# A change to a kernel

A Trainium2 kernel in raw Bass. Each change is traced through the code before it is run; then its result is given, and at the end why.

## The inputs

From the reference program:

~~~python
kernel_name = 'mk_xattn_seq_d2_seqx_r2_0ebb34'
~~~

The reference program's inputs, by name, type and shape:

~~~text
x: float32 [4, 2048, 512]
ctx_1024: float32 [4, 77, 512]
L0_xattn_Wq: float32 [512, 512]
L0_xattn_Wk: float32 [512, 512]
L0_xattn_Wv: float32 [512, 512]
L0_xattn_gamma_x: float32 [512]
L0_xattn_beta_x: float32 [512]
L0_xattn_gamma_f: float32 [512]
L0_xattn_beta_f: float32 [512]
L1_xattn_W_qkv: float32 [1536, 512]
L1_xattn_b_qkv: float32 [1536]
L1_xattn_W_o: float32 [512, 512]
L1_xattn_b_o: float32 [512]
L1_xattn_ln_gamma: float32 [512]
L1_xattn_ln_beta: float32 [512]
~~~

## The kernel

This version passes the check below. Parts that the changes do not touch are left out, as marked.

~~~python
from contextlib import ExitStack
import numpy as np
import concourse.bass as bass
from concourse import mybir
F32 = mybir.dt.float32
F32R = mybir.dt.float32r
F16 = mybir.dt.float16
ALU = mybir.AluOpType
ACT = mybir.ActivationFunctionType
AX = mybir.AxisListType
P = 128
HI, LO = 0, 1
X0, X1 = 0, 1
class Order:
    def __init__(self, in_round, where, first, steady):
        self.in_round, self.where, self.first, self.steady = in_round, where, first, steady
    def done(self, kind, t, b):
        m = b + self.where[kind, t]
        if isinstance(m, int):
            return sum(len(self.in_round(i)) for i in range(self.first, m)) + self.in_round(m).index((kind, t)) + 1
        n = len(self.in_round(2))
        before = sum(len(self.in_round(i)) for i in range(self.first, 2))
        return m * n + (before - 2 * n + self.in_round(2).index((kind, t)) + 1)
    def before(self, kind, t, b):
        n = self.done(kind, t, b) - 1
        return None if isinstance(n, int) and n == 0 else n
def build(nc, x, ctx_in, ctxT_in, wq0, wk0, wv0, gx, bx, gf, bf, w1T, bq1, bk1, bv1, woT, bo, lng, lnb, out):
    B, T, D = x.shape
    C = ctx_in.shape[1]
    H = 16
    HD = D // H
    KC = D // P
    TILES = 4
    ROWS = TILES * P
    BLOCKS = B * T // ROWS
    PER_BATCH = T // ROWS
    UNITS = 2 * TILES
    GH = P // HD
    GK = GH * C
    UK = 2 * GK
    CH = -(-UK // P)
    UP = CH * P
    VW = HD + 1
    EPS = 1e-5
    SCALE = 1.0 / float(np.sqrt(np.float32(HD)))
    BC = B * C
    spans = []
    slot = 0
    for j in range(CH):
        a, b = P * j // C, min(-(-min(P * (j + 1), UK) // C), UK // C)
        spans.append((a, b, slot))
        slot += b - a
    SLOTS = slot
    RENEWALS = GH + 1
    plan = {(0, 0): ("cT2", "wo1"), (0, 1): ("xT3", "wo2"), (0, 2): ("cT3", "qb0"), (0, 3): (None, "wo3"),
            (0, 4): (None, "qb1"), (0, 5): (None, "qb2"), (0, 6): (None, "qb3"), (0, 7): ("zT0", "zT1"),
            (1, 0): ("zT2", "zT3"), (1, 1): (None, "qa0"), (1, 2): (None, "qa1"), (1, 3): ("cT0", "qa2"),
            (1, 4): (None, "wo0"), (1, 5): ("cT1", "qa3"), (1, 6): ("xT0", "xT1"), (1, 7): ("xT2", None)}
    where = {(kind, t): {"zT": -1, "qa": -1, "xT": t // 3, "qb": 1, "cT": 1 + t // 2, "wo": 1 + (t + 2) // 3}[kind]
             for kind in ("zT", "qa", "xT", "qb", "cT", "wo") for t in range(4)}
    FIRST, STEADY = -1, BLOCKS - 2
    def exists(b):
        return not isinstance(b, int) or 0 <= b < BLOCKS
    def item_at(m, layer, u, place):
        name = plan[layer, u][place]
        if name is None:
            return None
        kind, t = name[:-1], int(name[-1])
        b = m - where[kind, t]
        return (kind, t, b) if exists(b) else None
    def items_of_round(m):
        found = [item_at(m, layer, u, place) for layer in range(2) for u in range(UNITS) for place in range(2)]
        return [i[:2] for i in found if i]
    MISC = Order(items_of_round, where, FIRST, STEADY)
    SPLIT = Order(lambda m: [i for i in items_of_round(m) if i[0] != "wo"], where, FIRST, STEADY)
    def step_before(m, layer, u):
        return (m, layer, u - 1) if u else (m, 0, UNITS - 1) if layer else (m - 1, 1, UNITS - 1)
    def in_turned(kind, t, b):
        return isinstance(b, int) and (kind, t, b) in [("qa", 1, 0), ("qa", 3, 0), ("qa", 1, 1), ("qa", 3, 1)] + [
            ("wo", 2, BLOCKS - 2), ("wo", 3, BLOCKS - 2), ("qb", 2, BLOCKS - 1), ("wo", 2, BLOCKS - 1)]
    def last_in_bank(m, layer, u):
        turned_bank = in_turned(*item_at(m, layer, u, 1))
        while not isinstance(m, int) or m >= FIRST:
            m, layer, u = step_before(m, layer, u)
            if turned_bank and unit_at(m, layer, u):
                return None, unit_at(m, layer, u)
            item = item_at(m, layer, u, 1)
            if item and in_turned(*item) == turned_bank:
                return item, None
        return None, None
    def unit(layer, b, u):
        if layer == 0:
            return u + 1 if isinstance(b, int) and b == 0 else b * (2 * UNITS) + (u + 1 - UNITS)
        return b * (2 * UNITS) + (u + 1 + (UNITS if isinstance(b, int) and b == BLOCKS - 1 else 2 * UNITS))
    def unit_at(m, layer, u):
        if u < 0:
            at = (1, m - 2, u + UNITS) if layer == 0 else (0, m, u + UNITS)
        elif u < UNITS:
            at = (layer, m - layer, u)
        else:
            at = (1, m - 1, u - UNITS) if layer == 0 else (0, m + 1, u - UNITS)
        return at if exists(at[1]) else None
    def is_int(n, top):
        return isinstance(n, int) and n <= top
    ctx = ExitStack()
    with ctx:
        def sb(name, shape, dt=F32):
            return ctx.enter_context(nc.sbuf_tensor(name, shape, dt))
        def sem(name):
            return ctx.enter_context(nc.semaphore(name))
        scores = ctx.enter_context(nc.psum_tensor("scores", [P, 2, 2, 512], F32))
        turned = ctx.enter_context(nc.psum_tensor("turned", [P, 2, 512], F32))
        heads_out = ctx.enter_context(nc.psum_tensor("heads_out", [P, 512], F32))
        misc = ctx.enter_context(nc.psum_tensor("misc", [P, 512], F32))
        ident = sb("ident", [P, P])
        ones = sb("ones", [P, P])
# ... lines 117 to 131 left out
        xT = [sb(f"xT{i}", [P, KC, ROWS], F32R) for i in range(2)]
        cT = [sb(f"cT{i}", [P, KC, ROWS], F32R) for i in range(2)]
        staging = B * 2 * H * VW
        q_all = sb("q_all", [P, 2 * KC * ROWS + max(2 * KC * ROWS, staging)], F16)
# ... lines 136 to 139 left out
        probT = [[sb(f"probT{i}{s}", [P, UP], F16) for s in range(2)] for i in range(2)]
        top = sb("top", [P, 2, 8])
        rden = sb("rden", [P, 2, 8])
        stat = sb("stat", [P, TILES, 6])
# ... lines 144 to 158 left out
        s_misc = sem("misc_made")
        s_high = sem("high_taken")
        s_low = sem("low_taken")
        s_scores = sem("scores_made")
        s_top = sem("top_found")
        s_sub = sem("top_subtracted")
# ... lines 165 to 192 left out
        s_fsplit = sem("context_split")
        s_whigh = sem("weights_high")
        s_wlow = sem("weights_low")
        s_kvmade = sem("keys_values_made")
        s_kfull = sem("keys_full")
# ... lines 198 to 208 left out
        RAW = (0, 1, 0, 1, 0, 1, 1)
        wk, wv = cT, w_o
        fT = [[w_q1[i][:, :, 0:BC] for i in range(2)], [xT[i][:, :, 0:BC] for i in range(2)]]
        craw = xin
# ... lines 213 to 220 left out
        def wview(w):
            return w.rearrange("(k p) n -> p k n", p=P)
        w1v = [w1T[:, i * D:(i + 1) * D].rearrange("(k p) n -> p k n", p=P) for i in range(3)]
        jobs = [(w1v[1], None, wk), (w1v[2], None, wv), (wview(wk0), None, wk), (wview(wv0), None, wv),
                (wview(wq0), GX, w_q0), (w1v[0], None, w_q1), (wview(woT), None, w_o)]
        LAYERS = (1, 0)
        def key_bank(g):
            return scores[:, g // 2, g % 2, :]
        def value_bank(b):
            return (turned[:, 0, :], turned[:, 1, :], heads_out[:], misc[:])[b]
        def vnow(l, i, half, s, n):
            return v_now[l][:, i, half * SLOTS + s:half * SLOTS + s + n, :]
        block = ctx.enter_context(nc.Block())
        places = []
        for j, (a, b, s) in enumerate(spans):
            for h in range(a, b):
                lo, hi = max(h * C, P * j), min((h + 1) * C, P * (j + 1))
                places.append((h, s + h - a, lo - h * C, hi - h * C, lo - P * j))
        def bank_of(kind, t, b):
            u = next((u for (_, u), (at_a, _) in plan.items() if at_a == f"{kind}{t}"), None)
            if u is not None:
                return scores[:, (u + 1) % 2, 0, :]
            return turned[:, 1, :] if in_turned(kind, t, b) else misc[:]
        @block.sync
        def _(sp):
            def raw(n):
                earlier = [i for i in range(n) if RAW[i] == RAW[n]]
                if earlier:
                    sp.wait_ge(s_wlow, earlier[-1] + 1)
                sp.dma_start(w_raw[RAW[n]][:], jobs[n][0]).then_inc(s_wraw[RAW[n]], 16)
            sp.dma_start(craw[0:C, :, :], ctx_in.rearrange("b c d -> c b d")).then_inc(s_ctx, 16)
            raw(0)
# ... lines 253 to 260 left out
            raw(3)
            def place(q):
                sp.wait_ge(s_vhigh, B * (q + 1))
                sp.wait_ge(s_vlow, B * (q + 1))
                v = v_all[LAYERS[q]][:].rearrange("p b i (half s) v -> p (b i) half s v", half=2)
                src = vst.rearrange("p i (half h) v -> p i half h v", half=2)
                for h, s, a, b, p0 in places:
                    sp.dma_start(v[p0:p0 + b - a, :, :, s, :], src[a:b, :, :, h, :]).then_inc(s_place, 16)
            sp.wait_ge(s_clear, 9)
            raw(4)
            place(0)
            raw(5)
            place(1)
            for c, src in enumerate((bo, lng, lnb)):
                sp.dma_start(rows_bc[:, c, :], src.partition_broadcast(P)).then_inc(s_rows, 16)
            def load(b, t):
                if not exists(b):
                    return
                src = x_v[b * TILES + t] if isinstance(b, int) else x_v[bass.ds(b * TILES + t, 1)].squeeze(0)
                blocks = b * 16
                sp.wait_ge(s_xin[t], blocks)
                sp.wait_ge(s_z[t], blocks)
                sp.dma_start(xnew[:, t, :], src).then_inc(s_x[t], 16)
            def keep(b, t):
                if not exists(b):
                    return
                if exists(b - 1):
                    sp.wait_ge(s_x1, (b - 1) * TILES + (t + 1))
                else:
                    sp.wait_ge(s_cz, B)
                    sp.wait_ge(s_x[t], 16)
                sp.dma_start(xin[:, t, :], xnew[:, t, :]).then_inc(s_xin[t], 16)
            def store(b, t):
                if not exists(b):
                    return
                dst = out_v[b * TILES + t] if isinstance(b, int) else out_v[bass.ds(b * TILES + t, 1)].squeeze(0)
                sp.wait_ge(s_fin, b * (2 * TILES) + 2 * (t + 1))
                sp.dma_start(dst, zc[:, t, :]).then_inc(s_stored[t], 16)
            def round_(m):
                store(m - 2, 0)
                keep(m + 1, 0)
                store(m - 2, 1)
                store(m - 2, 2)
                load(m + 2, 0)
                keep(m + 1, 1)
                store(m - 2, 3)
                load(m + 2, 1)
                keep(m + 1, 2)
                load(m + 2, 2)
                keep(m + 1, 3)
                load(m + 2, 3)
# ... lines 312 to 319 left out
            for t in range(TILES):
                sp.wait_ge(s_stored[t], 16 * BLOCKS)
        @block.gpsimd
        def _(pool):
# ... lines 324 to 331 left out
            def norm_steps(mean, var, r, sh, signal, before):
                n, w = var.shape
                pool.tensor_tensor(r, var, eps[0:n, 0:w], ALU.add).then_inc(signal, 1)
                pool.wait_ge(signal, before + 1)
                pool.tensor_tensor(r, r, minus_half[0:n, 0:w], ALU.pow).then_inc(signal, 1)
                pool.wait_ge(signal, before + 2)
                pool.tensor_tensor(sh, mean, r, ALU.mult).then_inc(signal, 1)
                pool.wait_ge(signal, before + 3)
                pool.tensor_tensor(sh, zero[0:n, 0:w], sh, ALU.subtract).then_inc(signal, 1)
# ... lines 341 to 351 left out
            def norm_columns(stats, r, sh, t, signal, before):
                norm_steps(stats[:, t, 0:1], stats[:, t, 1:2], r[:, t:t + 1], sh[:, t:t + 1], signal, before)
            def x_columns(b, t):
                if exists(b):
                    pool.wait_ge(s_stat, b * (2 * TILES) + 2 * (t + 1))
                    norm_columns(mv, rstd, shift, t, s_rs, b * (4 * TILES) + 4 * t)
            def last_columns(b, t):
                if exists(b):
                    pool.wait_ge(s_stat2, b * (2 * TILES) + 2 * (t + 1))
                    norm_columns(mv2, rstd2, shift2, t, s_rs2, b * (4 * TILES) + 4 * t)
            def add_x(b, t):
                if exists(b):
                    pool.wait_ge(s_xin[t], b * 16 + 16)
                    pool.wait_ge(s_norm, unit(0, b, 2 * t + 1))
                    pool.tensor_tensor(x1[:, t, :], x1[:, t, :], xin[:, t, :], ALU.add).then_inc(s_x1, 1)
            def bias_x1(b, t):
                if not exists(b):
                    return
                if isinstance(b, int) and b == 0:
                    pool.wait_ge(s_rows, 16 * 4)
                    pool.wait_ge(s_wlow, len(jobs))
                pool.wait_ge(s_x1, b * TILES + (t + 1))
                if exists(b - 1):
                    pool.wait_ge(s_low, MISC.done("wo", t, b - 1))
                pool.tensor_tensor(x1b[:, t, :], x1[:, t, :], rows_bc[:, 0, :], ALU.add).then_inc(s_x1b, 1)
            def finish(b, t):
                if not exists(b):
                    return
                n = b * (2 * TILES) + 2 * t
                r = zc[:, t, :]
                pool.wait_ge(s_applied, b * TILES + (t + 1))
                pool.tensor_tensor(r, r, rows_bc[:, 1, :], ALU.mult).then_inc(s_fin, 1)
                pool.wait_ge(s_fin, n + 1)
                pool.tensor_tensor(r, r, rows_bc[:, 2, :], ALU.add).then_inc(s_fin, 1)
            def round_(m):
                if is_int(m, 0):
                    for t in range(3):
                        x_columns(m + 1, t)
                bias_x1(m - 1, 1)
                bias_x1(m - 1, 2)
                last_columns(m - 2, 1)
                add_x(m, 0)
                last_columns(m - 2, 2)
                finish(m - 2, 1)
                bias_x1(m - 1, 3)
                last_columns(m - 2, 3)
                finish(m - 2, 2)
                add_x(m, 1)
                x_columns(m + 1, 3)
                finish(m - 2, 3)
                add_x(m, 2)
                add_x(m, 3)
                if not is_int(m, -1):
                    for t in range(3):
                        x_columns(m + 2, t)
                bias_x1(m, 0)
                last_columns(m - 1, 0)
                finish(m - 1, 0)
            for m in range(FIRST, 2):
                round_(m)
            with pool.Fori(2, STEADY) as m:
                round_(m)
            for m in range(STEADY, BLOCKS + 2):
                round_(m)
        def project(pe, dst, w, act, g, midway=lambda: None):
            n = 0
            for k in range(KC):
                if k == KC // 2:
                    midway()
                for a, b in ((HI, HI), (HI, LO), (LO, HI)):
                    mm = pe.matmul(dst, w[a][:, k, g * P:(g + 1) * P], act[b][:, k, :],
                                   start=(n == 0), stop=(n == 3 * KC - 1))
                    n += 1
            return mm
        @block.tensor
        def _(pe):
# ... lines 428 to 452 left out
                                           start=(n == 0), stop=(n == 3 * KC - 1))
                            n += 1
                    mm.then_inc(s_kvmade, 1)
            pe.wait_ge(s_kfull, 2 * KC)
            def query_bias(g):
                if g == 0:
                    pe.wait_ge(s_cols, 16 * 6)
                    pe.wait_ge(s_wraw[0], 16 * 3)
                for k in range(KC):
                    mm = pe.matmul(key_bank(1)[:, g:g + 1], w_raw[0][:, k, g * P:(g + 1) * P], cols[:, BX, k:k + 1],
                                   start=(k == 0), stop=(k == KC - 1))
                mm.then_inc(s_bias0, 1)
            turned_from = {"zT": zc, "xT": x1, "cT": zc}
            projections = {"qa": (w_q0, xT), "qb": (w_q1, xT)}
            def do_misc(m, layer, u, place, midway=lambda: None):
                item = item_at(m, layer, u, place)
                if item is None or item[0] in turned_from:
                    midway()
                if item is None:
                    return
                kind, t, b = item
                bank = bank_of(kind, t, b)
                if place == 1:
                    last, unit_before = last_in_bank(m, layer, u)
                    if last:
                        pe.wait_ge(s_low, MISC.done(*last))
                    elif unit_before:
                        pe.wait_ge(s_plow, 2 * unit(*unit_before))
                    elif isinstance(m, int) and m == -1:
                        pe.wait_ge(s_vfull, 2 * B)
                elif unit_at(m, layer, u + 1):
                    pe.wait_ge(s_sub, unit(*unit_at(m, layer, u + 1)))
                made_from = {("qa", 0): ("zT", 3), ("qb", 0): ("xT", 3)}
                if kind == "wo":
                    pe.wait_ge(s_low, MISC.done("cT", t, b))
                elif kind == "qa" and isinstance(b, int) and b == 0 and t == 0:
                    pe.wait_ge(s_wlow, 5)
                if (kind, t) in made_from:
                    pe.wait_ge(s_low, MISC.done(*made_from[kind, t], b))
                if kind in turned_from:
                    src = turned_from[kind]
                    if kind == "zT":
                        pe.wait_ge(s_z[t], b * 16 + 16)
                    elif kind == "xT":
                        pe.wait_ge(s_x1, b * TILES + (t + 1))
                    else:
                        pe.wait_ge(s_norm, unit(1, b, 2 * t + 1))
                    for k in range(KC):
                        mm = pe.transpose(bank[:, k * P:(k + 1) * P], src[:, t, k * P:(k + 1) * P], ident[:])
                elif kind in projections:
                    if isinstance(b, int) and b == 0 and t == 0 and kind == "qb":
                        pe.wait_ge(s_wlow, 6)
                    w, act = projections[kind]
                    mm = project(pe, bank, w, act, t, midway)
                else:
                    if isinstance(b, int) and b == 0 and t == 0:
                        pe.wait_ge(s_wlow, 7)
                    n = 0
                    for k in range(KC):
                        if k == KC // 2:
                            midway()
                        for i, j in ((HI, HI), (HI, LO), (LO, HI)):
                            mm = pe.matmul(bank, cT[i][:, k, t * P:(t + 1) * P], w_o[j][:, k, :],
                                           start=(n == 0), stop=(n == 3 * KC - 1))
                            n += 1
                mm.then_inc(s_misc, 1)
            def make_scores(layer, b, u, in_bank):
                t, half = u // 2, u % 2
                n = unit(layer, b, u)
                if u < 2:
                    pe.wait_ge(s_low, MISC.done("qb" if layer else "qa", 2 * u + 1, b))
                    if u == 0:
                        pe.wait_ge(s_kv[layer], b * RENEWALS + GH)
                if not is_int(n, 2):
                    pe.wait_ge(s_sub, n - 2)
                q = qT[layer]
                if in_bank:
                    pe.wait_ge(s_low, MISC.done(*in_bank))
                for g in range(2):
                    for r, (i, j) in enumerate(((HI, HI), (HI, LO), (LO, HI))):
                        mm = pe.matmul(scores[:, half, g, 0:GK], q[i][:, 2 * half + g, t * P:(t + 1) * P],
                                       k_now[layer][:, j, 2 * half + g, :], start=(r == 0), stop=(r == 2))
                mm.then_inc(s_scores, 1)
            def turn_prob(layer, b, u):
                n = unit(layer, b, u)
                pe.wait_ge(s_exp, n)
                if not is_int(n, 1):
                    pe.wait_ge(s_plow, 2 * n - 2)
                for c in range(CH):
                    mm = pe.transpose(turned[:, c // 3, c % 3 * P:(c % 3 + 1) * P],
                                      prob[u % 2][:, c * P:(c + 1) * P], ident[:])
                    if c in (2, CH - 1):
                        mm.then_inc(s_turned, 1)
            def weigh_values(layer, b, u):
                n = unit(layer, b, u)
                if not is_int(n, 1):
                    pe.wait_ge(s_norm, n - 1)
                if u == 0:
                    pe.wait_ge(s_kv[layer], b * RENEWALS + RENEWALS)
                half, y = u % 2, heads_out
                pt = probT
                for c, (h0, h1, s) in enumerate(spans):
                    if c in (0, 3):
                        pe.wait_ge(s_plow, 2 * n - (1 if c == 0 else 0))
                    for i, j in ((HI, HI), (HI, LO), (LO, HI)):
                        mm = pe.matmul(y[:, h0 * VW:h1 * VW], pt[i][u % 2][:, c * P:(c + 1) * P],
                                       vnow(layer, j, half, s, h1 - h0),
                                       start=(c == 0 and i == HI and j == HI),
                                       stop=(c == CH - 1 and i == LO), skip_group_check=True)
                mm.then_inc(s_pv, 1)
            def round_(m):
                for layer in range(2):
                    for u in range(UNITS):
                        now, last, after_next = (unit_at(m, layer, u + i) for i in (0, -1, 2))
                        if now:
                            turn_prob(*now)
                        if last:
                            weigh_values(*last)
                        if after_next:
                            make_scores(*after_next, item_at(*step_before(m, layer, u), 0))
                        do_misc(m, layer, u, 1, midway=lambda: do_misc(m, layer, u, 0))
                        if isinstance(m, int) and m == -1 and (layer, u) in ((0, 7), (1, 0)):
                            query_bias(2 * layer)
                            query_bias(2 * layer + 1)
            for m in range(FIRST, 2):
                round_(m)
            with pe.Fori(2, STEADY) as m:
                round_(m)
            for m in range(STEADY, BLOCKS + 2):
                round_(m)
        targets = {"zT": xT, "xT": xT, "cT": cT}
        def high_low(kind, t, b, i):
            if kind in targets:
                return targets[kind][i][:, :, t * P:(t + 1) * P], bank_of(kind, t, b).rearrange("p (k r) -> p k r", k=KC)
            return qT[0 if kind == "qa" else 1][i][:, t, :], bank_of(kind, t, b)
        bias_col = {"qa": BQ0, "qb": BQ}
        @block.scalar
        def _(act):
            def weights_high(n):
                _, scale, (high, _low) = jobs[n]
                raw = w_raw[RAW[n]]
                act.wait_ge(s_wraw[RAW[n]], 16 * RAW[:n + 1].count(RAW[n]))
                if n in (2, 3, 5, 6):
                    act.wait_ge(s_kvmade, {2: KC, 3: 2 * KC, 5: 4 * KC, 6: 4 * KC}[n])
                if scale is None:
                    act.activation(high[:], raw[:], ACT.Copy).then_inc(s_whigh, 1)
                    return
                act.wait_ge(s_cols, 16 * 6)
                for k in range(KC):
                    ins = act.activation(high[:, k, :], raw[:, k, :], ACT.Copy, scale=cols[:, scale, k:k + 1])
                ins.then_inc(s_whigh, 1)
            def key_high(q, g):
                act.wait_ge(s_kfull, KC * q + g + 1)
                act.activation(k_all[LAYERS[q]][:, :, HI, g, :], kf[g % 2].rearrange("p (b c) -> p b c", b=B),
                               ACT.Copy).then_inc(s_khigh, 1)
            def value_high(q, b):
                act.wait_ge(s_vfull, B * q + b + 1)
                if q and not b:
                    act.wait_ge(s_place, 16 * len(places))
                act.activation(vst[0:C, 2 * b + HI, :, 0:HD], vf[b % 2][0:C, :].rearrange("p (h d) -> p h d", h=H),
                               ACT.Copy).then_inc(s_vhigh, 1)
            weights_high(0)
            act.wait_ge(s_crs, 4)
            for b in range(B):
                act.activation(zc[0:C, b, :], craw[0:C, b, :], ACT.Identity, bias=shift[0:C, b:b + 1],
                               scale=rstd[0:C, b:b + 1]).then_inc(s_cz, 1)
            weights_high(1)
            for g in range(KC):
                key_high(0, g)
            weights_high(2)
            for b in range(B):
                value_high(0, b)
            weights_high(3)
            for g in range(KC):
                key_high(1, g)
            weights_high(4)
            for b in range(B):
                value_high(1, b)
            def take_high(item):
                if item is None or item[0] == "wo":
                    return
                kind, t, b = item
                act.wait_ge(s_misc, MISC.done(kind, t, b))
                if kind == "qa" and isinstance(b, int) and b == 0 and t == 0:
                    act.wait_ge(s_bq0, 1)
                dst, src = high_low(kind, t, b, HI)
                if kind in bias_col:
                    act.activation(dst, src, ACT.Identity, bias=cols[:, bias_col[kind], t:t + 1]).then_inc(s_high, 1)
                else:
                    act.activation(dst, src, ACT.Copy).then_inc(s_high, 1)
            def normalise(b, t):
                if not exists(b):
                    return
                if isinstance(b, int) and b == 0:
                    act.wait_ge(s_cturn, KC)
                elif isinstance(b, int) and b <= 2:
                    act.wait_ge(s_misc, MISC.done("zT", t, b - 1))
                else:
                    act.wait_ge(s_stored[t], 16 * (b - 2))
                act.wait_ge(s_rs, b * (4 * TILES) + 4 * (t + 1))
                act.activation(zc[:, t, :], xnew[:, t, :], ACT.Identity, bias=shift[:, t:t + 1],
                               scale=rstd[:, t:t + 1]).then_inc(s_z[t], 16)
            def apply_last(b, t):
                if not exists(b):
                    return
                act.wait_ge(s_rs2, b * (4 * TILES) + 4 * (t + 1))
                act.activation(zc[:, t, :], zc[:, t, :], ACT.Identity, bias=shift2[:, t:t + 1],
                               scale=rstd2[:, t:t + 1]).then_inc(s_applied, 1)
            def renew_kv(layer, b, part):
                if not exists(b):
                    return
                n = b // PER_BATCH
                if isinstance(b, int) and b == 0:
                    act.wait_ge(s_clear, 11)
                    act.wait_ge(s_klow, 2 * KC)
                    if part == GH:
                        act.wait_ge(s_place, 16 * len(places) * 2)
                elif part == 0:
                    act.wait_ge(s_scores, unit(layer, b - 1, UNITS - 1))
                elif part == GH:
                    act.wait_ge(s_pv, unit(layer, b - 1, UNITS - 1))
                a = k_all[layer] if part < GH else v_all[layer]
                src = a[:, n] if isinstance(n, int) else a[:, bass.ds(n, 1)].squeeze(1)
                if part < GH:
                    r = slice(part * HD, (part + 1) * HD)
                    act.activation(k_now[layer][r, :, :, part * C:(part + 1) * C], src[r], ACT.Copy)\
                       .then_inc(s_kv[layer], 1)
                else:
                    act.activation(v_now[layer][:], src, ACT.Copy).then_inc(s_kv[layer], 1)
            def exponent(layer, b, u):
                act.wait_ge(s_sub, unit(layer, b, u))
                p = prob[u % 2][:, 0:UK]
                act.activation(p, p, ACT.Exp).then_inc(s_exp, 1)
            def prob_high(layer, b, u):
                for part, (a, z) in enumerate(((0, 3 * P), (3 * P, UP))):
                    act.wait_ge(s_turned, 2 * unit(layer, b, u) - 1 + part)
                    act.activation(probT[HI][u % 2][:, a:z], turned[:, part, 0:z - a], ACT.Copy).then_inc(s_phigh, 1)
            def round_(m):
                for layer in range(2):
                    for u in range(UNITS):
                        now, ahead = (unit_at(m, layer, u + i) for i in (0, 1))
                        take_high(item_at(*step_before(m, layer, u), 1))
                        if now:
                            prob_high(*now)
                        if ahead:
                            exponent(*ahead)
                        early = (layer, u) in ((0, 7), (1, 0), (1, 6), (1, 7))
                        if early:
                            take_high(item_at(m, layer, u, 0))
                        if layer == 0 and u in (3, 4, 5):
                            apply_last(m - 2, u - 2)
                        if layer == 0 and u in (5, 6):
                            normalise(m + 1, u - 5)
                        if layer == 0 and u == 6:
                            normalise(m + 1, 2)
                        if layer == 0 and u == 7:
                            normalise(m + 1, 3)
                        if layer == 1 and u == 6:
                            apply_last(m - 1, 0)
                        if layer == 0:
                            for part in {0: (0,), 1: (1, 2), 2: (3,), 4: (4,)}.get(u, ()):
                                renew_kv(1, m - 1, part)
                        else:
                            for part in {0: (0,), 1: (1,), 2: (2, 3), 4: (4,)}.get(u, ()):
                                renew_kv(0, m + 1, part)
                        if not early:
                            take_high(item_at(m, layer, u, 0))
                        if layer == 1 and isinstance(m, int) and m == 0 and u in (0, 3):
                            weights_high(5 if u == 0 else 6)
            for m in range(FIRST, 2):
                round_(m)
            with act.Fori(2, STEADY) as m:
                round_(m)
            for m in range(STEADY, BLOCKS + 2):
                round_(m)
        @block.vector
        def _(dve):
            dve.wait_ge(s_ctx, 16)
            for b in range(B):
                dve.bn_stats(stat[0:C, b, :], craw[0:C, b, :]).then_inc(s_cstat, 1)
                dve.wait_ge(s_cstat, 2 * b + 1)
                dve.bn_aggr(mv[0:C, b, :], stat[0:C, b, :]).then_inc(s_cstat, 1)
            def split_context(q):
                high, low = fT[LAYERS[q]]
                dve.tensor_copy(high, fnT).then_inc(s_fsplit, 1)
                dve.wait_ge(s_fsplit, 2 * q + 1)
                dve.tensor_tensor(low, fnT, high.bitcast(F32), ALU.subtract).then_inc(s_fsplit, 1)
            def weights_low(n):
                _, scale, (high, low) = jobs[n]
                raw = w_raw[RAW[n]]
                dve.wait_ge(s_whigh, n + 1)
                if scale is None:
                    dve.tensor_tensor(low[:], raw[:], high[:].bitcast(F32), ALU.subtract).then_inc(s_wlow, 1)
                    return
                for k in range(KC):
                    ins = dve.scalar_tensor_tensor(low[:, k, :], raw[:, k, :], cols[:, scale, k:k + 1],
                                                   high[:, k, :].bitcast(F32), ALU.mult, ALU.subtract)
                ins.then_inc(s_wlow, 1)
            def key_full(q, g):
                n = KC * q + g + 1
                dve.wait_ge(s_kvmade, 2 * KC * q + g + 1)
                if n > 2:
                    dve.wait_ge(s_klow, n - 2)
                dve.tensor_scalar(kf[g % 2], key_bank(g)[:, 0:BC], SCALE, cols[:, BKS if LAYERS[q] else ZERO, g:g + 1],
                                  ALU.mult, ALU.add).then_inc(s_kfull, 1)
            def key_low(q, g):
                n = KC * q + g + 1
                dve.wait_ge(s_kfull, n)
                dve.wait_ge(s_khigh, n)
                k = k_all[LAYERS[q]]
                dve.tensor_tensor(k[:, :, LO, g, :], kf[g % 2].rearrange("p (b c) -> p b c", b=B), k[:, :, HI, g, :],
                                  ALU.subtract).then_inc(s_klow, 1)
            def value_full(q, b):
                n = B * q + b + 1
                dve.wait_ge(s_kvmade, 2 * KC * q + KC + b + 1)
                if n > 2:
                    dve.wait_ge(s_vlow, n - 2)
                if LAYERS[q]:
                    dve.wait_ge(s_rows, 16)
                    dve.tensor_tensor(vf[b % 2][0:C, :], value_bank(b)[0:C, :], bv_bc[0:C, :],
                                      ALU.add).then_inc(s_vfull, 1)
                else:
                    dve.tensor_copy(vf[b % 2][0:C, :], value_bank(b)[0:C, :]).then_inc(s_vfull, 1)
            def value_low(q, b):
                n = B * q + b + 1
                dve.wait_ge(s_vfull, n)
                dve.wait_ge(s_vhigh, n)
                dve.tensor_tensor(vst[0:C, 2 * b + LO, :, 0:HD], vf[b % 2][0:C, :].rearrange("p (h d) -> p h d", h=H),
                                  vst[0:C, 2 * b + HI, :, 0:HD], ALU.subtract).then_inc(s_vlow, 1)
            def split_all(q, full, low):
                full(q, 0)
                for i in range(1, 4):
                    full(q, i)
                    low(q, i - 1)
                low(q, 3)
            def x_stats(b, t):
                dve.wait_ge(s_x[t], b * 16 + 16)
                if exists(b - 1):
                    dve.wait_ge(s_z[t], b * 16)
                elif t == 0:
                    dve.wait_ge(s_cz, B)
                dve.bn_stats(stat[:, t, :], xnew[:, t, :]).then_inc(s_stat, 1)
            def x_aggr(b, t):
                dve.wait_ge(s_stat, b * (2 * TILES) + (2 * t + 1))
                dve.memset(idle_dve[:], 0.0)
                dve.bn_aggr(mv[:, t, :], stat[:, t, :]).then_inc(s_stat, 1)
            dve.wait_ge(s_ctxT, 16)
            split_context(0)
            dve.wait_ge(s_cols, 16 * 6)
            dve.tensor_scalar(cols[:, BKS, :], cols[:, BK, :], SCALE, None, ALU.mult).then_inc(s_bks, 1)
            dve.memset(cols[:, ZERO, :], 0.0).then_inc(s_bks, 1)
            dve.wait_ge(s_bks, 2)
# ... lines 805 to 823 left out
            def take_low(item):
# ... lines 825 to 827 left out
                if kind == "wo":
                    dve.wait_ge(s_misc, MISC.done(kind, t, b))
                    dve.wait_ge(s_x1b, b * TILES + (t + 1))
                    dve.tensor_tensor(zc[:, t, :], bank_of(kind, t, b), x1b[:, t, :], ALU.add).then_inc(s_low, 1)
                    return
                dve.wait_ge(s_high, SPLIT.done(kind, t, b))
                dst, src = high_low(kind, t, b, LO)
                high, _ = high_low(kind, t, b, HI)
                if kind in bias_col:
                    dve.scalar_tensor_tensor(dst, src, cols[:, bias_col[kind], t:t + 1], high, ALU.add,
                                             ALU.subtract).then_inc(s_low, 1)
                else:
                    dve.tensor_tensor(dst, src, high.bitcast(F32), ALU.subtract).then_inc(s_low, 1)
            def last_stats(b, t):
                dve.wait_ge(s_low, MISC.done("wo", t, b))
                dve.bn_stats(stat2[:, t, :], zc[:, t, :]).then_inc(s_stat2, 1)
            def last_aggr(b, t):
                dve.wait_ge(s_stat2, b * (2 * TILES) + (2 * t + 1))
                dve.memset(idle_dve[:], 0.0)
                dve.bn_aggr(mv2[:, t, :], stat2[:, t, :]).then_inc(s_stat2, 1)
            def seen_scores(u):
                return scores[:, u % 2, :, 0:GK].rearrange("p g (h c) -> p g h c", c=C), \
                    top[:, u % 2, :].rearrange("p (g h) -> p g h", g=2)
            def find_top(layer, b, u):
                s, mx = seen_scores(u)
                dve.wait_ge(s_scores, unit(layer, b, u))
                dve.tensor_reduce(mx, s, AX.X, ALU.max).then_inc(s_top, 1)
            def subtract_top(layer, b, u):
                n = unit(layer, b, u)
                s, mx = seen_scores(u)
                dve.wait_ge(s_top, n)
                if not is_int(n, 2):
                    dve.wait_ge(s_turned, 2 * n - 4)
                dve.tensor_tensor(prob[u % 2][:, 0:UK].rearrange("p (g h c) -> p g h c", g=2, c=C), s,
                                  mx.unsqueeze(3).to_broadcast([P, 2, GH, C]),
                                  ALU.subtract).then_inc(s_sub, 1)
            def prob_low(layer, b, u, part):
                a, z = ((0, 3 * P), (3 * P, UP))[part]
                dve.wait_ge(s_phigh, 2 * unit(layer, b, u) - 1 + part)
                dve.tensor_tensor(probT[LO][u % 2][:, a:z], turned[:, part, 0:z - a], probT[HI][u % 2][:, a:z],
                                  ALU.subtract).then_inc(s_plow, 1)
            y = heads_out[:, 0:8 * VW].rearrange("p (h v) -> p h v", v=VW)
            def invert(layer, b, u):
                dve.wait_ge(s_pv, unit(layer, b, u))
                dve.reciprocal(rden[:, u % 2, :], y[:, :, HD]).then_inc(s_rden, 1)
            def norm_heads(layer, b, u):
                t, half = u // 2, u % 2
                dve.wait_ge(s_rden, unit(layer, b, u))
                to = (x1, zc)[layer][:, t, half * (D // 2):(half + 1) * (D // 2)]
                if layer == 0 and exists(b - 1):
                    dve.wait_ge(s_x1b, (b - 1) * TILES + (t + 1))
                if layer == 1:
                    if exists(b + 2):
                        dve.wait_ge(s_misc, MISC.done("zT", t, b + 2))
                    else:
                        dve.wait_ge(s_stored[t], 16 * b)
                dve.tensor_tensor(to.rearrange("p (h d) -> p h d", d=HD), y[:, :, 0:HD],
                                  rden[:, u % 2, :].unsqueeze(2).to_broadcast([P, 8, HD]),
                                  ALU.mult).then_inc(s_norm, 1)
            def stats_at(m, layer, u):
                if isinstance(m, int) and m == 0 and layer == 0 and u < 3:
                    return x_stats, x_aggr, 1, u
                if layer == 0 and u in (2, 3, 4):
                    at = last_stats, last_aggr, m - 2, u - 1
                elif layer == 0 and u == 5:
                    at = x_stats, x_aggr, m + 1, 3
                elif layer == 1 and u in (1, 2, 4):
                    at = x_stats, x_aggr, m + 2, {1: 0, 2: 1, 4: 2}[u]
                elif layer == 1 and u == 5:
                    at = last_stats, last_aggr, m - 1, 0
                else:
                    return None
                if not exists(at[2]) or is_int(m, -1):
                    return None
                return at
            def round_(m):
                for layer in range(2):
                    for u in range(UNITS):
                        now, last, ahead = (unit_at(m, layer, u + i) for i in (0, -1, 1))
                        if ahead:
                            find_top(*ahead)
                        take_low(item_at(*step_before(m, layer, u), 0))
                        take_low(item_at(*step_before(m, layer, u), 1))
                        if ahead:
                            subtract_top(*ahead)
                        if now:
                            prob_low(*now, 0)
                        if last:
                            invert(*last)
                        if now:
                            prob_low(*now, 1)
                        stats = stats_at(m, layer, u)
                        if stats:
                            first_part, second_part, b, t = stats
                            first_part(b, t)
                        if last:
                            norm_heads(*last)
                        if stats:
                            second_part(b, t)
                        if isinstance(m, int) and m == -1 and layer == 1 and u == 0:
                            dve.wait_ge(s_bias0, KC)
                            dve.tensor_copy(cols[:, BQ0, :], key_bank(1)[:, 0:KC]).then_inc(s_bq0, 1)
                            dve.wait_ge(s_bq0, 1)
                        if layer == 1 and isinstance(m, int) and m == 0 and u in (0, 3):
                            weights_low(5 if u == 0 else 6)
            for m in range(FIRST, 2):
                round_(m)
            with dve.Fori(2, STEADY) as m:
                round_(m)
            for m in range(STEADY, BLOCKS + 2):
                round_(m)
_OUT = ((4, 2048, 512), "float32")
def kernel(x, ctx_1024, L0_xattn_Wq, L0_xattn_Wk, L0_xattn_Wv, L0_xattn_gamma_x, L0_xattn_beta_x,
           L0_xattn_gamma_f, L0_xattn_beta_f, L1_xattn_W_qkv, L1_xattn_b_qkv, L1_xattn_W_o, L1_xattn_b_o,
           L1_xattn_ln_gamma, L1_xattn_ln_beta):
    import concourse.bacc as bacc
    from concourse.bass_utils import run_bass_kernel_spmd
    def column(v):
        return np.ascontiguousarray(np.asarray(v).reshape(4, 128).T)
# ... lines 947 to 961 left out
    args = [nc.dram_tensor(n, a.shape, mybir.dt.from_np(a.dtype), kind="ExternalInput").ap()
            for n, a in arrays.items()]
    out = nc.dram_tensor("result", _OUT[0], F32, kind="ExternalOutput").ap()
    build(nc, *args, out)
    return run_bass_kernel_spmd(nc, [arrays], core_ids=[0]).results[0]["result"]
~~~

## The check

Each version is built for the chip and then run in the instruction-level simulator with its race detector on. The run must end, and the outputs must be finite and agree with the reference within bounds. A version can fail by a data race, a semaphore race, a deadlock, NaN or inf, wrong values, a read of memory that it has not written, or a refusal by the build. The simulator fills memory that was never written with NaN and refuses most reads of bytes that still belong to an earlier tile. The race detector takes semaphore waits and drains, with what follows from them, as order. Queue order serves between TensorE's matmuls and transposes, except in the row-tile case below; on another engine it does not order a compute instruction's write after an earlier compute instruction's read, whatever the distance. It also counts as data races, when nothing orders them, two engines on one PSUM bank and 32-partition quadrant, reads included; two matmuls from different row tiles of one tiling mode into one bank and quadrant; and two Pool instructions in which different Q7 cores both read or both write the same 16 partitions, the cores being counted from each operand's start partition. A wait on an engine's compute instruction covers its earlier compute instructions. Most reads of SBUF or PSUM bytes last written under another tensor's name are refused, padding included.

## Change 1, to the kernel above

~~~diff
--- before.py
+++ after.py
@@ -52,17 +52,27 @@
         slot += b - a
     SLOTS = slot
     RENEWALS = GH + 1
+    def is_int(n, top):
+        return isinstance(n, int) and n <= top
     plan = {(0, 0): ("cT2", "wo1"), (0, 1): ("xT3", "wo2"), (0, 2): ("cT3", "qb0"), (0, 3): (None, "wo3"),
             (0, 4): (None, "qb1"), (0, 5): (None, "qb2"), (0, 6): (None, "qb3"), (0, 7): ("zT0", "zT1"),
             (1, 0): ("zT2", "zT3"), (1, 1): (None, "qa0"), (1, 2): (None, "qa1"), (1, 3): ("cT0", "qa2"),
             (1, 4): (None, "wo0"), (1, 5): ("cT1", "qa3"), (1, 6): ("xT0", "xT1"), (1, 7): ("xT2", None)}
+    plan_0 = {(0, 2): (None, "zT0"), (0, 3): (None, "zT1"), (0, 4): (None, "zT2"), (0, 5): (None, "zT3"),
+              (0, 6): (None, "qa0"), (0, 7): (None, "qa1"), (1, 0): (None, "qa2"), (1, 1): (None, "qa3"),
+              (1, 2): ("xT0", "xT1"), (1, 3): ("xT2", None)}
+    plan_16 = {(0, 0): ("cT2", "wo1"), (0, 1): ("xT3", "cT3"), (0, 2): (None, "qb0"), (0, 3): (None, "qb1"),
+               (0, 4): (None, "qb2"), (0, 5): (None, "qb3"), (1, 0): (None, "wo2"), (1, 1): (None, "wo3"),
+               (1, 3): ("cT0", None), (1, 4): (None, "wo0"), (1, 5): ("cT1", None)}
+    def plan_of(m):
+        return plan_0 if isinstance(m, int) and m == 0 else plan_16 if isinstance(m, int) and m == BLOCKS else plan
     where = {(kind, t): {"zT": -1, "qa": -1, "xT": t // 3, "qb": 1, "cT": 1 + t // 2, "wo": 1 + (t + 2) // 3}[kind]
              for kind in ("zT", "qa", "xT", "qb", "cT", "wo") for t in range(4)}
     FIRST, STEADY = -1, BLOCKS - 2
     def exists(b):
         return not isinstance(b, int) or 0 <= b < BLOCKS
     def item_at(m, layer, u, place):
-        name = plan[layer, u][place]
+        name = plan_of(m).get((layer, u), (None, None))[place]
         if name is None:
             return None
         kind, t = name[:-1], int(name[-1])
@@ -75,9 +85,17 @@
     SPLIT = Order(lambda m: [i for i in items_of_round(m) if i[0] != "wo"], where, FIRST, STEADY)
     def step_before(m, layer, u):
         return (m, layer, u - 1) if u else (m, 0, UNITS - 1) if layer else (m - 1, 1, UNITS - 1)
+    def a_item_before(m, layer, u):
+        for _ in range(3):
+            m, layer, u = step_before(m, layer, u)
+            if item_at(m, layer, u, 0) or not isinstance(m, int):
+                return item_at(m, layer, u, 0)
+            m, layer, u = step_before(m, layer, u)
+        return None
     def in_turned(kind, t, b):
-        return isinstance(b, int) and (kind, t, b) in [("qa", 1, 0), ("qa", 3, 0), ("qa", 1, 1), ("qa", 3, 1)] + [
-            ("wo", 2, BLOCKS - 2), ("wo", 3, BLOCKS - 2), ("qb", 2, BLOCKS - 1), ("wo", 2, BLOCKS - 1)]
+        return isinstance(b, int) and (kind, t, b) in [
+            ("qa", 1, 0), ("qa", 3, 0), ("qa", 3, 1), ("cT", 3, BLOCKS - 2), ("qb", 1, BLOCKS - 1),
+            ("qb", 3, BLOCKS - 1), ("wo", 2, BLOCKS - 1)]
     def last_in_bank(m, layer, u):
         turned_bank = in_turned(*item_at(m, layer, u, 1))
         while not isinstance(m, int) or m >= FIRST:
@@ -100,8 +118,6 @@
         else:
             at = (1, m - 1, u - UNITS) if layer == 0 else (0, m + 1, u - UNITS)
         return at if exists(at[1]) else None
-    def is_int(n, top):
-        return isinstance(n, int) and n <= top
     ctx = ExitStack()
     with ctx:
         def sb(name, shape, dt=F32):
@@ -237,7 +253,8 @@
                 lo, hi = max(h * C, P * j), min((h + 1) * C, P * (j + 1))
                 places.append((h, s + h - a, lo - h * C, hi - h * C, lo - P * j))
         def bank_of(kind, t, b):
-            u = next((u for (_, u), (at_a, _) in plan.items() if at_a == f"{kind}{t}"), None)
+            steps = plan_of(b + where[kind, t]).items()
+            u = next((u for (_, u), (at_a, _) in steps if at_a == f"{kind}{t}"), None)
             if u is not None:
                 return scores[:, (u + 1) % 2, 0, :]
             return turned[:, 1, :] if in_turned(kind, t, b) else misc[:]
@@ -384,20 +401,27 @@
                 pool.wait_ge(s_fin, n + 1)
                 pool.tensor_tensor(r, r, rows_bc[:, 2, :], ALU.add).then_inc(s_fin, 1)
             def round_(m):
+                late = isinstance(m, int) and m == BLOCKS
                 if is_int(m, 0):
-                    for t in range(3):
+                    for t in range(TILES):
                         x_columns(m + 1, t)
                 bias_x1(m - 1, 1)
-                bias_x1(m - 1, 2)
+                if not late:
+                    bias_x1(m - 1, 2)
                 last_columns(m - 2, 1)
                 add_x(m, 0)
+                if late:
+                    finish(m - 2, 1)
+                    bias_x1(m - 1, 2)
                 last_columns(m - 2, 2)
-                finish(m - 2, 1)
+                if not late:
+                    finish(m - 2, 1)
                 bias_x1(m - 1, 3)
                 last_columns(m - 2, 3)
                 finish(m - 2, 2)
                 add_x(m, 1)
-                x_columns(m + 1, 3)
+                if not is_int(m, 0):
+                    x_columns(m + 1, 3)
                 finish(m - 2, 3)
                 add_x(m, 2)
                 add_x(m, 3)
@@ -462,6 +486,8 @@
                     mm = pe.matmul(key_bank(1)[:, g:g + 1], w_raw[0][:, k, g * P:(g + 1) * P], cols[:, BX, k:k + 1],
                                    start=(k == 0), stop=(k == KC - 1))
                 mm.then_inc(s_bias0, 1)
+            for g in range(KC):
+                query_bias(g)
             turned_from = {"zT": zc, "xT": x1, "cT": zc}
             projections = {"qa": (w_q0, xT), "qb": (w_q1, xT)}
             def do_misc(m, layer, u, place, midway=lambda: None):
@@ -482,6 +508,8 @@
                         pe.wait_ge(s_vfull, 2 * B)
                 elif unit_at(m, layer, u + 1):
                     pe.wait_ge(s_sub, unit(*unit_at(m, layer, u + 1)))
+                elif a_item_before(*step_before(m, layer, u)):
+                    pe.wait_ge(s_low, MISC.done(*a_item_before(*step_before(m, layer, u))))
                 made_from = {("qa", 0): ("zT", 3), ("qb", 0): ("xT", 3)}
                 if kind == "wo":
                     pe.wait_ge(s_low, MISC.done("cT", t, b))
@@ -569,11 +597,8 @@
                         if last:
                             weigh_values(*last)
                         if after_next:
-                            make_scores(*after_next, item_at(*step_before(m, layer, u), 0))
+                            make_scores(*after_next, a_item_before(m, layer, u))
                         do_misc(m, layer, u, 1, midway=lambda: do_misc(m, layer, u, 0))
-                        if isinstance(m, int) and m == -1 and (layer, u) in ((0, 7), (1, 0)):
-                            query_bias(2 * layer)
-                            query_bias(2 * layer + 1)
             for m in range(FIRST, 2):
                 round_(m)
             with pe.Fori(2, STEADY) as m:
@@ -696,17 +721,20 @@
                             prob_high(*now)
                         if ahead:
                             exponent(*ahead)
-                        early = (layer, u) in ((0, 7), (1, 0), (1, 6), (1, 7))
+                        at_b = item_at(m, layer, u, 1)
+                        early = at_b is None or at_b[0] in targets
                         if early:
                             take_high(item_at(m, layer, u, 0))
-                        if layer == 0 and u in (3, 4, 5):
+                        if isinstance(m, int) and m == BLOCKS and (layer, u) in ((0, 3), (1, 2), (1, 3)):
+                            apply_last(m - 2, 1 if layer == 0 else u)
+                        elif layer == 0 and u in (3, 4, 5) and not (isinstance(m, int) and m == BLOCKS):
                             apply_last(m - 2, u - 2)
-                        if layer == 0 and u in (5, 6):
-                            normalise(m + 1, u - 5)
-                        if layer == 0 and u == 6:
-                            normalise(m + 1, 2)
-                        if layer == 0 and u == 7:
-                            normalise(m + 1, 3)
+                        if isinstance(m, int) and m == 0:
+                            if layer == 0 and 1 <= u < 1 + TILES:
+                                normalise(1, u - 1)
+                        elif layer == 0 and u >= 5:
+                            for t in {5: (0,), 6: (1, 2), 7: (3,)}[u]:
+                                normalise(m + 1, t)
                         if layer == 1 and u == 6:
                             apply_last(m - 1, 0)
                         if layer == 0:
@@ -717,8 +745,8 @@
                                 renew_kv(0, m + 1, part)
                         if not early:
                             take_high(item_at(m, layer, u, 0))
-                        if layer == 1 and isinstance(m, int) and m == 0 and u in (0, 3):
-                            weights_high(5 if u == 0 else 6)
+                        if layer == 1 and isinstance(m, int) and m == 0 and u in (1, 4):
+                            weights_high(5 if u == 1 else 6)
             for m in range(FIRST, 2):
                 round_(m)
             with act.Fori(2, STEADY) as m:
@@ -885,8 +913,12 @@
                                   rden[:, u % 2, :].unsqueeze(2).to_broadcast([P, 8, HD]),
                                   ALU.mult).then_inc(s_norm, 1)
             def stats_at(m, layer, u):
-                if isinstance(m, int) and m == 0 and layer == 0 and u < 3:
-                    return x_stats, x_aggr, 1, u
+                if isinstance(m, int) and m == 0 and layer == 0:
+                    return (x_stats, x_aggr, 1, u) if u < TILES else None
+                if isinstance(m, int) and m == BLOCKS and layer == 0 and u > 2:
+                    return None
+                if isinstance(m, int) and m == BLOCKS and layer == 1 and u in (1, 2):
+                    return last_stats, last_aggr, m - 2, u + 1
                 if layer == 0 and u in (2, 3, 4):
                     at = last_stats, last_aggr, m - 2, u - 1
                 elif layer == 0 and u == 5:
@@ -928,8 +960,8 @@
                             dve.wait_ge(s_bias0, KC)
                             dve.tensor_copy(cols[:, BQ0, :], key_bank(1)[:, 0:KC]).then_inc(s_bq0, 1)
                             dve.wait_ge(s_bq0, 1)
-                        if layer == 1 and isinstance(m, int) and m == 0 and u in (0, 3):
-                            weights_low(5 if u == 0 else 6)
+                        if layer == 1 and isinstance(m, int) and m == 0 and u in (1, 4):
+                            weights_low(5 if u == 1 else 6)
             for m in range(FIRST, 2):
                 round_(m)
             with dve.Fori(2, STEADY) as m:
~~~

### Trace

1. Hunks in order:
   - `is_int` moves up. `plan_0` and `plan_16` reorder rounds 0 and 16.
   - `a_item_before` is new, and the `in_turned` list changes.
   - `bank_of` uses the round's plan (`scores[:, x, 0]`, `turned[:, 1]`, `misc`).
   - Pool `round_` reorders `x_columns`, `bias_x1` and `finish` (s_rs, s_x1b, s_fin).
   - `query_bias` moves ahead of the rounds (`key_bank(1)`, s_bias0).
   - `do_misc` and `make_scores` get new bank waits on s_low.
   - ACT changes `early`, `apply_last`, `normalise` and `weights_high` 5 and 6.
   - DVE changes `stats_at` and `weights_low`.

2. Counts. BLOCKS is 16 and the loop covers rounds 2 to 13.
   - Old round 0 keeps only zT0-3 and qa0-3 (b=1) and xT0-2 (b=0). `plan_0` holds exactly these.
   - Old round 16 keeps cT2, cT3, wo1-3 of 14 and xT3, qb0-3, cT0, cT1, wo0 of 15. `plan_16` holds exactly these.
   - Round totals in `Order.done` are therefore unchanged, and positions come from the same `items_of_round`. PE runs place 0 inside `midway`, before place 1 increments; ACT and DVE take place 0 first. One order holds on all three.

3. `query_bias` early. Is `key_bank(1)` = `scores[:, 0, 1]` free? `pe.wait_ge(s_kfull, 2 * KC)` stands just before. `s_wraw[0]` at 48 needs raw(4), which waits on s_wlow 3 and s_clear 9, not on later PE work. The next writer is `make_scores(0,0,0)` at (-1,1,6), which waits for qa1's s_low. That comes after the DVE copy of the bias at (1,0). The bank survives until read.

4. Round 0, zT.
   - DVE runs `x_stats(1,u)` at (0,u) for u=0..3. Pool runs `x_columns(1,0..3)` at the round's start. ACT runs `normalise(1,u-1)` at u=1..4, and PE turns zT0-3 at (0,2)-(0,5).
   - Each consumer is one step behind its producer. load(1,t) needs only keep(0,t) and s_z[t]=16 from round -1.
   - Is zc free? `act.wait_ge(s_misc, MISC.done("zT", t, b - 1))` covers the b=0 read. mv and rstd are protected by `dve.wait_ge(s_z[t], b * 16)`.
   - s_rs order is b=1 t=0..3, then b=2; round -1 does all of b=0, and the later call is skipped by `not is_int(m, 0)`.

5. Round 0, qa. Does qa0 for b=1 overwrite qT[0] while b=0 scores read it? `make_scores(0,0,7)` is issued at (0,5) and qa0 at (0,6). ACT writes only after qa0's s_misc, and the TensorE page of the Trainium skill says matmuls finish in program order. xT is rewritten at (1,2) after qa3 at (1,1), by the same argument.

6. Round 0 banks.
   - qa3 in `turned`: `last_in_bank` reaches (0,7), unit (0,0,7), so PE waits s_plow 16.
   - The next `turn_prob` (0,1,0) waits s_exp, hence s_sub, which DVE issues at (1,7) after taking qa3.
   - xT0 uses scores half 1 with no unit ahead, and `a_item_before` gives None. `turn_prob(7)` on PE already waited s_exp 8, so unit 7's scores were subtracted.
   - `make_scores` at (1,6) looks back to (1,3), xT2; at (1,7) to (1,2), xT0. Both wait.

7. Round 16 banks. No layer-0 unit exists.
   - cT3 in `turned` waits s_plow of unit (1,14,7); qb1 waits cT3's s_low; qb3 waits qb1's.
   - qb0 waits wo1, and wo2 waits qb2, all in misc.
   - cT2 at (0,0) waits xT0 through the new `elif`. xT3 at (0,1) waits xT2.
   - `make_scores(1,15,0)` at (0,6) finds xT3 five steps back. Half 1 at (0,7) cannot reach cT2, seven back, yet `u < 2` makes it wait for qb3's s_low, which follows cT2.
   - `turn_prob(1,15,0)` waits s_exp, whose subtract follows qb3's low at DVE (0,6).

8. Round 16 tail, deadlock question.
   - wo2 and wo3 run at (1,0) and (1,1). DVE takes them at (1,1) and (1,2), with `last_stats` t=2, 3 there. ACT applies at (1,2) and (1,3).
   - `norm_heads(1,15,2)` at DVE (1,3) needs store(14,1). Pool's `finish(14,1)` now precedes `bias_x1(15,2)`, which waits for wo2. Without that the chain would be longer; as printed it closes.
   - Unit 4 at (1,5) needs store(14,2): Pool passes `bias_x1(15,3)` after wo3's low at DVE (1,2), then finishes tile 2. Unit 6 at (1,7) needs store(14,3), applied at ACT (1,3).
   - s_stat2, s_rs2, s_applied and s_fin stay in tile order 1, 2, 3, then (15,0). x1b tile 2 is overwritten only after wo2's s_low.

9. `early`. In ordinary rounds it gives the old four places. With place 1 absent (round 15 (1,3), cT0), PE issues place 0 at once. It waits s_sub for unit 4 and s_norm for unit 1, which come before anything later in that ACT step, so no cycle forms.

10. Round 17 uses `plan`. cT3 at (0,2) finds cT2 two steps back in the same half and waits for its low. wo2 in `turned` waits s_plow of unit (1,15,7), and wo1 waits wo0. cT2 has no earlier item within reach, but `turn_prob` of unit 7 came after that unit's subtract.

11. Weights 5 and 6, now at (1,1) and (1,4) of round 0.
   - qb0 of b=0 waits s_wlow 6 in round 1, and wo0 waits 7. Pool's `bias_x1(0,0)` waits 7 at the end of round 0, and nothing DVE needs before (1,4) sits behind it.
   - SP's raw(6) waits s_wlow 6, and its place is in left-out lines. DVE now runs `x_stats(2,0)` at (1,1) ahead of `weights_low(5)`, needing load(2,0) from SP's round 0. Should raw(6) stand before that load, the two would block each other; behind the round-0 loads it is safe, since load(2,3) needs only s_x1 4 and s_z[3] 32, both available. The printed lines do not settle it.

12. Weighing. Counts, banks, write-after-read pairs and the round-16 chains all close on printed lines. The riskiest new access is qa3 in `turned` next to the probabilities, closed by `pe.wait_ge(s_plow, 2 * unit(*unit_before))`. The unseen position of raw(6) leaves a deadlock as the only live alternative. The forecast is a pass.

Verdict before the run: it passes the check (chance of passing: 80 in 100).

### Result

The version passed the check.

## Why change 1 passed

A near version failed with a data race:

~~~text
PsumBankConflict: PSUM bank conflict (core 0): PE WRITE(scores) and the earlier Activation READ(scores) both use PSUM bank 0, partitions 0-31, and nothing orders them: the earlier instruction is Activation instruction #89 and engine PE is only synchronized with Activation instructions through #87.
Prior Instruction I-5497 : ACT Activation wait:S[misc_made]>=19 out=[dt.float32r@xT0_set+256:[[2048, 128], [512, 4], [1, 128]]] in=[dt.float32@scores_set:[[2048, 128], [1, 512]], 0, 1, 0] func=ActivationFunctionType.Copy  update:S[high_taken]++1
[cut]
~~~

From that version to this one:

~~~diff
--- before.py
+++ after.py
@@ -86,4 +86,11 @@
     def step_before(m, layer, u):
         return (m, layer, u - 1) if u else (m, 0, UNITS - 1) if layer else (m - 1, 1, UNITS - 1)
+    def a_item_before(m, layer, u):
+        for _ in range(3):
+            m, layer, u = step_before(m, layer, u)
+            if item_at(m, layer, u, 0) or not isinstance(m, int):
+                return item_at(m, layer, u, 0)
+            m, layer, u = step_before(m, layer, u)
+        return None
     def in_turned(kind, t, b):
         return isinstance(b, int) and (kind, t, b) in [
@@ -502,4 +509,6 @@
                 elif unit_at(m, layer, u + 1):
                     pe.wait_ge(s_sub, unit(*unit_at(m, layer, u + 1)))
+                elif a_item_before(*step_before(m, layer, u)):
+                    pe.wait_ge(s_low, MISC.done(*a_item_before(*step_before(m, layer, u))))
                 made_from = {("qa", 0): ("zT", 3), ("qb", 0): ("xT", 3)}
                 if kind == "wo":
@@ -589,5 +598,5 @@
                             weigh_values(*last)
                         if after_next:
-                            make_scores(*after_next, item_at(*step_before(m, layer, u), 0))
+                            make_scores(*after_next, a_item_before(m, layer, u))
                         do_misc(m, layer, u, 1, midway=lambda: do_misc(m, layer, u, 0))
             for m in range(FIRST, 2):
~~~

It could most easily have broken in round 0. `plan_0` puts `"xT2"` at `(1, 3)`, so `bank_of` gives half (3+1)%2 = 0, the first bank of `scores`. Unit (0,1,0) writes half 0 at (1,6), when its predecessor (1,5) has no item at place 0.

The near version's `make_scores(*after_next, item_at(*step_before(m, layer, u), 0))` therefore got None. Its remaining waits cover qa1 of block 1, the key renewals of block 1 (`s_kv[0]` 9, which Activation finishes at (1,2)) and earlier subtractions, and none of these covers the reading of xT2, which Activation takes at (1,3).

The message fits. The Activation read waits `misc_made` 19, and round -1 makes 8 items and round 0 makes 11, so xT2 is the 19th. Its output at `xT0_set+256` is tile 2, and it reads bank 0. The PE write is cut off; it is likely the first matmul of unit (0,1,0).

`a_item_before(m, layer, u)` looks back one, three and five steps, which is the same bank half. From (1,6) it reaches (1,3), and `pe.wait_ge(s_low, MISC.done(*in_bank))` waits for the low part, which itself follows the high one. In the old order xT2 stood at (1,7) and one step back sufficed.

The deciding rule, no two engines on one bank and quadrant without order, is in the check and the message. The Trainium skill's PSUM page says the chip raises `PSUM_COLLISION`.

The trace in hindsight. The forecast was right. Step 6 decided it: "`make_scores` at (1,6) looks back to (1,3), xT2; at (1,7) to (1,2), xT0" is exactly the order the near version lacked for xT2. The last step ranked qa3 in `turned` as the riskiest access, while the near run failed on the `scores` bank. Recounted and holding: s_plow 16 for qa3, cT2 seven steps before (0,7), xT3 five before (0,6), and `s_wraw[0]` 48. Step 11 left open the place of raw(6), in left-out lines; the pass settles that no deadlock arises there in the simulator."}

To carry over. When a schedule moves items that share a PSUM bank with another producer, recompute for each next write to that bank which item used it last, and check that a wait covers that item and not only the one a fixed number of steps back.
